# A change to a kernel

A Trainium2 kernel in raw Bass. Each change is traced through the code before it is run; then its result is given, and at the end why.

## The inputs

From the reference program:

~~~python
kernel_name = 'mk_gnn_ffn_d2_gnn_r8_62f190'
~~~

The reference program's inputs, by name, type and shape:

~~~text
x: float32 [6250, 256]
src: int32 [100000]
dst: int32 [100000]
edge_attr_256: float32 [100000, 256]
L0_gnn_W_f: float32 [256, 128]
L0_gnn_a_src_f: float32 [4, 32]
L0_gnn_a_dst_f: float32 [4, 32]
L0_gnn_b_f: float32 [128]
L0_gnn_W_b: float32 [256, 128]
L0_gnn_a_src_b: float32 [4, 32]
L0_gnn_a_dst_b: float32 [4, 32]
L0_gnn_b_b: float32 [128]
L0_gnn_W_fuse: float32 [256, 256]
L0_gnn_b_fuse: float32 [256]
L0_gnn_gamma: float32 [256]
L0_gnn_beta: float32 [256]
L0_gnn_run_mean: float32 [256]
L0_gnn_run_var: float32 [256]
L0_ffn_Wg: float32 [256, 8]
L0_ffn_bg: float32 [8]
L0_ffn_W1: float32 [8, 256, 512]
L0_ffn_b1: float32 [8, 512]
L0_ffn_W2: float32 [8, 512, 256]
L0_ffn_b2: float32 [8, 256]
L1_gnn_Wq: float32 [256, 256]
L1_gnn_bq: float32 [256]
L1_gnn_Wk: float32 [256, 256]
L1_gnn_bk: float32 [256]
L1_gnn_Wv: float32 [256, 256]
L1_gnn_bv: float32 [256]
L1_gnn_We: float32 [256, 256]
L1_gnn_Ws: float32 [256, 256]
L1_gnn_bs: float32 [256]
L1_ffn_W_fx: float32 [256, 512]
L1_ffn_b_fx: float32 [512]
L1_ffn_W_x: float32 [256, 512]
L1_ffn_b_x: float32 [512]
L1_ffn_W_slice: float32 [64, 64]
L1_ffn_b_slice: float32 [64]
L1_ffn_W_q: float32 [64, 64]
L1_ffn_W_k: float32 [64, 64]
L1_ffn_W_v: float32 [64, 64]
L1_ffn_W_out: float32 [512, 256]
L1_ffn_b_out: float32 [256]
L1_ffn_temperature: float32 [1, 8, 1, 1]
~~~

## The kernel

This version passes the check below. Parts that the changes do not touch are left out, as marked.

~~~python
import concourse.bass as bass
from concourse import mybir
from contextlib import ExitStack
FP32 = mybir.dt.float32
BF16 = mybir.dt.bfloat16
I32 = mybir.dt.int32
ALU = mybir.AluOpType
ACT = mybir.ActivationFunctionType
AX = mybir.AxisListType
P = 128
N, D = 6250, 256
E = 100000
NI = -(-N // P)
NG, GT = 7, 7
assert NG * GT == NI
B = 8
T = 784
EP = P * T
NBLK = T // B
LO = 64
# ... lines 21 to 24 left out
TW = 136
BIG = 1.0e30
LN_EPS = BN_EPS = 1e-5
EXP = 8
HID = 512
PARTS = (2, 3, 2)
# ... lines 31 to 35 left out
class Chip:
    def semaphores(self, phase, prefix):
        made = []
        def semaphore(name):
            made.append(self.nc.alloc_semaphore(prefix + name))
            return made[-1]
        def clear():
            self.nc.clear_and_free_semaphores(made)
            self.nc.all_engine_barrier()
        phase.callback(clear)
        return semaphore
# ... lines 47 to 63 left out
def over_groups(eng, prepare, step):
    prepare(0, 0)
    with eng.Fori(0, NG // 2) as i:
# ... lines 67 to 72 stand in the diff
    return [(p0, 112), (112, p1)]
def one_hots(c, oh, ol, t0, k):
    nc = c.nc
    digit = lambda q, n: c.dig[:, k, q, bass.ds(t0, B)].unsqueeze(1).to_broadcast([P, n, B])
    nc.vector.tensor_tensor(oh, c.places[:], digit(0, P), ALU.is_equal)
    return nc.vector.tensor_tensor(ol, c.places[:, 0:LO, :], digit(1, LO), ALU.is_equal)
def ends_of_segments(c, v, hist, offs, tmp, junk, base, ends):
    tt, ts = c.nc.vector.tensor_tensor, c.nc.vector.tensor_scalar
# ... lines 81 to 96 left out
def count_targets(c):
    nc, A = c.nc, c.A
    U = 2
    key, rec = c.key, c.rec
    with ExitStack() as s:
        sb = lambda n, shape, dt=FP32: s.enter_context(nc.sbuf_tensor(n, shape, dt))
# ... lines 103 to 106 left out
        with ExitStack() as s1:
            sb1 = lambda n, shape, dt=FP32: s1.enter_context(nc.sbuf_tensor(n, shape, dt))
            sem = c.semaphores(s1, "h_")
            pb = lambda n: s1.enter_context(nc.psum_tensor(n, [P, 512], FP32))
# ... lines 111 to 114 left out
            junk, tot, offs = sb1("h_junk", [P, P]), sb1("h_tot", [P, 1]), sb1("h_offs", [P, 1])
            zeros = c.ar[:].rearrange("p t h -> p (t h)")
# ... lines 117 to 123 left out
            xln = sb1("t_xln", [P, GT, D])
# ... lines 125 to 129 left out
            kz, kld, made, used, hd, hc, off, bd, rz, wr, ids, rd, rw, vs = (sem(n) for n in (
# ... lines 131 to 142 left out
            def _(sp):
# ... lines 144 to 153 left out
                for p0, p1 in slices_of(0, P - 1):
                    sp.dma_start(c.x[p0:p1, :], x[p0 * NI:p1 * NI, :].rearrange("(p i) d -> p (i d)", i=NI)).then_inc(x_in, 16)
# ... lines 156 to 164 left out
                for a in c.st:
                    sp.dma_start(a[0:EP, :].rearrange("(p t) w -> p (t w)", p=P), zeros).then_inc(rz, 16)
                sp.wait_ge(rd, 1)
                sp.dma_start(c.rec_d.rearrange("(p t) w -> p t w", p=P), rec[:]).then_inc(rw, 16)
# ... lines 169 to 183 left out
            def _(v):
# ... lines 185 to 204 left out
                def count(n):
# ... lines 206 to 232 left out
            def _(act):
# ... lines 234 to 244 left out
                def turned(g):
# ... lines 246 to 263 left out
            def _(pe):
                pe.wait_ge(const_made, 1)
                nc.tensor.matmul(psH[:, 0:LO], c.zrow[:, 0:P], c.zrow[:, 0:LO], start=True, stop=False)
                def count(n):
# ... lines 268 to 351 left out
        def rank_pass(k, rec_out):
            with ExitStack() as s2:
                sb2 = lambda n, shape, dt=FP32: s2.enter_context(nc.sbuf_tensor(f"s{k}_{n}", shape, dt))
                sem = c.semaphores(s2, f"s{k}_")
                pb = lambda n, shape=(P, 512), dt=FP32: s2.enter_context(nc.psum_tensor(f"s{k}_{n}", list(shape), dt))
# ... lines 357 to 362 left out
                rank = sb2("rank", [P, 3, B])
# ... lines 364 to 376 left out
                def _(sp):
                    with when(sp):
                        sp.sem_inc(rows_free, U)
                        with sp.Fori(0, NBLK // U) as i:
                            for u in range(U):
                                sp.wait_ge(sct[u], (i + 1) * (16 * B))
                                sp.sem_inc(rows_free, 1)
# ... lines 384 to 429 left out
                def _(act):
                    with when(act):
                        with act.Fori(0, NBLK // U) as i:
                            for u in range(U):
                                blk = i * U + u
                                act.wait_ge(tp, blk + 1)
                                nc.scalar.activation(oht[:, u, :, :].rearrange("p j n -> p (j n)"), psT[u][:, :],
                                                     ACT.Copy).then_inc(tpc, 1)
                                for j in range(B // 2):
                                    act.wait_ge(hu, (blk + U) * (B // 2) + j)
                                    nc.scalar.activation(tab[:, j, :], psH[:, 0:LO], ACT.Copy).then_inc(tbc, 1)
# ... lines 441 to 473 left out
                def _(pool):
                    with when(pool):
                        with pool.Fori(0, NBLK // U) as i:
                            for u in range(U):
                                pool.wait_ge(pd, i * U + u + 1)
                                c.alone(pool)
                                for j in range(B):
                                    pool.indirect_dma_start(rec_out, bass.IndirectOffsetOnAxis(ap=pos[:, u, j:j + 1], axis=0),
                                                            row[:, u, j, :], None).then_inc(sct[u], 16)
                        for u in range(U):
                            pool.wait_ge(sct[u], 16 * B * (NBLK // U))
        rank_pass(0, c.rec_d)
def exchange(c, v, src, dst, k, j):
    tt = c.nc.vector.tensor_tensor
# ... lines 488 to 496 left out
        last = tt(large, lo, hi, ALU.max)
    elif j == 1 or groups == 1 or blocks == 2:
        split = lambda a: a.rearrange("p (m d g) j -> p m d g j", d=2, g=groups)
        whole = dst[:]
        turned = lambda at, step: bass.AP(whole.tensor, at, [whole.ap[0]] + [
# ... lines 502 to 504 left out
        last = tt(turned(j, n - j), trim(lo), trim(hi), ALU.max)
# ... lines 506 to 514 left out
        last = exchange(c, v, cur, other, k, 1 << e)
        cur, other = other, cur
    return cur, other, last
def target_logits(c):
    nc = c.nc
    tab = c.t1
    with ExitStack() as s:
        sb = lambda n, shape, dt=FP32: s.enter_context(nc.sbuf_tensor(f"a0_{n}", shape, dt))
        sem = c.semaphores(s, "a0_")
        val = sb("val", [P, T, 4])
        first = sb("first", [P, TW])
        rl, fg, vl = (sem(n) for n in ("rl", "fg", "vl"))
        block = s.enter_context(nc.Block())
        keys = c.rec[:, :, 0]
        @block.sync
        def _(sp):
            sp.dma_start(c.rec[:], c.rec_d.rearrange("(p t) w -> p t w", p=P)).then_inc(rl, 16)
            sp.dma_start(val[:], c.st[0][0:EP, :].rearrange("(p t) w -> p t w", p=P)).then_inc(vl, 16)
            sp.wait_ge(vl, 16)
        @block.gpsimd
        def _(pool):
            pool.wait_ge(rl, 16)
            c.alone(pool)
            pool.indirect_dma_start(first[:], None, tab, bass.IndirectOffsetOnAxis(ap=c.rec[:, 0, 0:1], axis=0)).then_inc(fg, 16)
            pool.wait_ge(fg, 16)
# ... lines 540 to 554 left out
def graph_passes(c):
# ... lines 556 to 561 left out
    with ExitStack() as s:
        sb = lambda n, shape, dt=FP32: s.enter_context(nc.sbuf_tensor(f"g_{n}", shape, dt))
        sem = c.semaphores(s, "g_")
# ... lines 565 to 576 left out
        spare = [s.enter_context(nc.psum_tensor(f"g_spare{n}", [P, 512], FP32)) for n in range(2)]
        oh, ol = sb("oh", [P, U, P, B], BF16), sb("ol", [P, U, LO, B], BF16)
        hist, tmp, base = sb("hist", [P, LO]), sb("tmp", [P, LO]), sb("base", [P, LO])
        junk, tot, offs, ends = sb("junk", [P, P]), sb("tot", [P, 1]), sb("offs", [P, 1]), sb("ends", [P, 2, LO], I32)
# ... lines 581 to 592 left out
        block = s.enter_context(nc.Block())
# ... lines 594 to 868 left out
def order_attributes(c):
    nc, A = c.nc, c.A
    U = 2
    with ExitStack() as s:
        sb = lambda n, shape, dt=FP32: s.enter_context(nc.sbuf_tensor("o_" + n, shape, dt))
        sem = c.semaphores(s, "o_")
        idx, rows = sb("idx", [P, U, B, 4], I32), sb("rows", [P, U, B, D])
        staged, so0, so1, g0, g1, free = (sem(n) for n in ("staged", "so0", "so1", "g0", "g1", "free"))
        so, got = [so0, so1], [g0, g1]
        block = s.enter_context(nc.Block())
        @block.gpsimd
        def _(pool):
            with pool.If(c.flag_on(pool) > 0):
                with pool.Fori(0, NBLK // U) as i:
                    for u in range(U):
                        pool.wait_ge(free, i * U + u + 1)
                        c.alone(pool)
                        nc.gpsimd.tensor_copy(idx[:, u], c.rec[:, bass.ds((i * U + u) * B, B), :]).then_inc(staged, 1)
                        pool.wait_ge(staged, i * U + u + 1)
                        c.alone(pool)
                        for j in range(B):
                            pool.indirect_dma_start(rows[:, u, j, :], None, A["edge_attr_256"],
                                                    bass.IndirectOffsetOnAxis(ap=idx[:, u, j, 2:3], axis=0)).then_inc(got[u], 16)
        @block.sync
        def _(sp):
            with sp.If(c.flag_on(sp) > 0):
                sp.sem_inc(free, U)
                with sp.Fori(0, NBLK // U) as i:
                    for u in range(U):
                        sp.wait_ge(got[u], (i + 1) * (16 * B))
                        sp.dma_start(c.ea_sorted.rearrange("(p t) w -> p (t w)", p=P)[:, bass.ds((i * U + u) * (B * D), B * D)],
                                     rows[:, u, :, :]).then_inc(so[u], 16)
                        sp.wait_ge(so[u], (i + 1) * 16)
                        sp.sem_inc(free, 1)
def edge_pass(c):
# ... lines 904 to 907 left out
    with ExitStack() as s:
        sb = lambda n, shape, dt=FP32: s.enter_context(nc.sbuf_tensor(f"e1_{n}", shape, dt))
        sem = c.semaphores(s, "e1_")
        pb = lambda n: s.enter_context(nc.psum_tensor(f"e1_{n}", [P, 512], FP32))
# ... lines 912 to 919 left out
        wv, before = sb("wv", [P, B, D]), sb("before", [P, D])
        st = sb("st", [P, U, B, SW])
        ld, gq0, gq1, eg0, eg1, used, exd, cwd, dnd, std, so0, so1, free, dump, tp, tcp, ep, ed = (
            sem(n) for n in ("ld", "gq0", "gq1", "eg0", "eg1", "used", "exd", "cwd", "dnd", "std", "so0",
                             "so1", "free", "dump", "tp", "tcp", "ep", "ed"))
# ... lines 925 to 928 left out
        block = s.enter_context(nc.Block())
        nrows = B // 2 * 16
        @block.sync
        def _(sp):
# ... lines 933 to 938 left out
            def load_attributes(b, u):
                at_ = bass.ds(b * (B * D), B * D)
                rows = lambda a: a.rearrange("(p t) w -> p (t w)", t=T)[:, at_]
# ... lines 942 to 1115 left out
def join_tails(c, layer, other_loads=None):
# ... lines 1117 to 1120 left out
    with ExitStack() as s:
        sb = lambda n, shape, dt=FP32: s.enter_context(nc.sbuf_tensor(f"j{layer}_{n}", shape, dt))
        sem = c.semaphores(s, f"j{layer}_")
        pb = lambda n: s.enter_context(nc.psum_tensor(f"j{layer}_{n}", [P, 512], FP32))
        nxt = sb("nxt", [P, nd], I32)
        last, opened, key, first, before = (sb(n, [P, nd]) for n in ("last", "open", "key", "first", "before"))
        same, pen = sb("same", [P, nd, P]), sb("pen", [P, nd, P])
# ... lines 1128 to 1130 left out
        none, nth, kidx, rowof, rowto = sb("none", [P, nd]), sb("nth", [P, 1]), sb("kidx", [P, nd], I32), sb("rowof", [P, nd], I32), sb("rowto", [P, nd], I32)
# ... lines 1132 to 1140 left out
        keyed, found, fetched, counted, weighed, powers, joined, stored = (sem(n) for n in (
            "keyed", "found", "fetched", "counted", "weighed", "powers", "joined", "stored"))
        block = s.enter_context(nc.Block())
        @block.sync
        def _(sp):
            sp.wait_ge(nz, 1)
            firsts = (c.rec_d.rearrange("(p t) w -> p t w", t=T)[:, 0, 0:1], c.first_s)
            for d in range(nd):
                with nc.allow_non_contiguous_dma("one word of each partition's first record"):
                    sp.dma_start(nxt[0:P - 1, d:d + 1], firsts[d][1:P, :]).then_inc(nl, 16)
            if other_loads is not None:
                other_loads(sp)
            sp.wait_ge(nl, 16 * nd)
# ... lines 1154 to 1245 left out
        def _(act):
            act.wait_ge(xd, 1)
            nc.scalar.activation(fac[:], fac[:], ACT.Exp).then_inc(fd, 1)
            act.wait_ge(weighed, 1)
            nc.scalar.activation(both[:].rearrange("p n d h -> p (n d h)"), both[:].rearrange("p n d h -> p (n d h)"),
                                 ACT.Exp).then_inc(powers, 1)
# ... lines 1252 to 1265 left out
def combine_directions(c):
    nc, A = c.nc, c.A
    HH, ROW = 4, P + 8
    with ExitStack() as s:
        sb = lambda n, shape, dt=FP32: s.enter_context(nc.sbuf_tensor(f"c0_{n}", shape, dt))
        sem = c.semaphores(s, "c0_")
        pb = lambda n: s.enter_context(nc.psum_tensor(f"c0_{n}", [P, 512], FP32))
        endn = sb("endn", [P, 2, NI], I32)
        rows, own = sb("rows", [P, 2, 2, GT, ROW]), sb("own", [P, 2, 2, GT, TW])
# ... lines 1275 to 1282 left out
        ends_in, ld, var_in, var_out, ready, shift, shifted = (sem(n) for n in (
# ... lines 1284 to 1286 left out
        block = s.enter_context(nc.Block())
# ... lines 1288 to 1309 left out
        def _(pool):
            pool.wait_ge(ends_in, 32)
            for g in range(NG):
                if g >= 2:
                    pool.wait_ge(used, g - 1)
                c.alone(pool)
                for d in range(2):
                    for j in range(GT):
                        pool.indirect_dma_start(rows[:, g % 2, d, j, :], None, c.state0[d][0:EP + 1, :],
                                                bass.IndirectOffsetOnAxis(ap=endn[:, d, g * GT + j:g * GT + j + 1], axis=0)
                                                ).then_inc(got[g % 2], 16)
# ... lines 1321 to 1379 left out
            def step(g, par, ahead):
                if ahead:
                    weigh(g + 1, 1 - par)
                fuse(g)
# ... lines 1384 to 1393 left out
            def step(g, par, ahead):
                if ahead:
                    exps(g + 1, 1 - par)
                for j in range(GT):
                    act.wait_ge(tr, g * GT + j + 1)
                    nc.scalar.activation(cT[:, :, j * P:(j + 1) * P],
                                         psT[j % 2][:, 0:2 * P].rearrange("p (k n) -> p k n", k=2), ACT.Copy).then_inc(tc, 1)
# ... lines 1401 to 1428 left out
def normalize_group(c, v, w, xln, g, vin, root, xr):
    layernorm_stats(c, v, w, lambda j: c.x[:, bass.ds((g * GT + j) * D, D)], GT, vin, root, g + 1)
    for j in range(GT):
        c.nc.vector.tensor_scalar(xln[:, j, 0:D], c.x[:, bass.ds((g * GT + j) * D, D)], w["mv"][:, j, 0:1],
                                  w["rstd"][:, j:j + 1], ALU.subtract, ALU.mult).then_inc(xr, 1)
# ... lines 1434 to 1448 left out
def experts(c):
# ... lines 1450 to 1452 left out
    with ExitStack() as s:
        sb = lambda n, shape, dt=FP32: s.enter_context(nc.sbuf_tensor("m_" + n, shape, dt))
        sem = c.semaphores(s, "m_")
        pb = lambda n: s.enter_context(nc.psum_tensor("m_" + n, [P, 512], FP32))
# ... lines 1457 to 1461 left out
        xln = part(0, 2 * GT * D).rearrange("p (u j d) -> p u j d", u=2, j=GT)
# ... lines 1463 to 1471 left out
        gate, rank = sb("gate", [P, GT, EXP]), sb("rank", [P, GT, EXP])
        gt, eq = sb("gt", [P, GT, EXP, EXP]), sb("eq", [P, GT, EXP, EXP])
        lower = sb("lower", [P, EXP, EXP])
        mask = [sb(f"mask{n}", [P, EXP, k * GT]) for n, k in enumerate(PARTS)]
        pref = [sb(f"pref{n}", [P, EXP, k * GT]) for n, k in enumerate(PARTS)]
        again = [sb(f"again{n}", [P, EXP, k * GT]) for n, k in enumerate(PARTS)]
        val = sb("val", [P, EXP, max(PARTS) * GT])
        top, both = sb("top", [P, max(PARTS) * GT]), sb("both", [P, max(PARTS) * GT])
        cnt, tilef, begin, base = (sb(n, [P, EXP]) for n in ("cnt", "tilef", "begin", "base"))
        tilei = sb("tilei", [P, EXP], I32)
        count_up = sb("count_up", [P, NT])
# ... lines 1483 to 1489 stand in the diff
        xtd, xtc, hd, hb, gl, htd, htc, yd, yb, fu = (sem(n) for n in (
            "xtd", "xtc", "hd", "hb", "gl", "htd", "htc", "yd", "yb", "fu"))
        sc, fg = [sem(f"sc{r}") for r in range(4)], [sem(f"fg{r}") for r in range(4)]
        lx, st = [sem(f"lx{r}") for r in range(R3)], [sem(f"st{r}") for r in range(R3)]
        block = s.enter_context(nc.Block())
        col = lambda i: c.x[:, i * D:(i + 1) * D]
        first_col = [sum(PARTS[:n]) * GT for n in range(len(PARTS) + 1)]
        part_of_tile = lambda t: max(n for n in range(len(PARTS)) if TILES[n] <= t)
        at_slot = lambda i, k: bass.IndirectOffsetOnAxis(ap=slot[:, i, k:k + 1], axis=0)
# ... lines 1499 to 1502 left out
        def _(sp):
            sp.dma_start(wg[:], A["L0_ffn_Wg"].rearrange("(k p) n -> p k n", p=P)).then_inc(ld, 16)
            sp.dma_start(bg[:], row_bcast(A["L0_ffn_bg"], 0, EXP)).then_inc(ld, 16)
# ... lines 1506 to 1512 left out
            def load(t):
                n = part_of_tile(t)
                if t == TILES[n]:
                    for r in range(4):
                        sp.wait_ge(sc[r], 32 * of_ring(first_col[n + 1], r, 4))
# ... lines 1518 to 1520 left out
            def store(t):
                sp.wait_ge(yb, t + 1)
                sp.dma_start(tile_rows(c.ys, t), rows_out[:, t % R3, :]).then_inc(st[t % R3], 16)
            sp.wait_ge(ldw, 64 * EXP)
            sp.wait_ge(md, NG)
# ... lines 1526 to 1535 left out
        def _(pool):
# ... lines 1537 to 1541 left out
            for n in range(len(PARTS)):
                nc.gpsimd.memset(again[n][:, :, 0:1], 0.0)
            nc.gpsimd.affine_select(out=lower[:], in_=lower[:], compare_op=ALU.is_gt, fill=0.0, base=0,
                                    pattern=[[1, EXP], [-1, EXP]], channel_multiplier=0).then_inc(lw, 1)
            for i in range(NI):
                pool.wait_ge(rowr, i + 1)
# ... lines 1548 to 1554 stand in the diff
                for i in range(first_col[n], first_col[n + 1]):
                    if i >= 4:
                        pool.wait_ge(fu, i - 3)
                        c.alone(pool)
                    for k in range(2):
                        pool.indirect_dma_start(got[:, i % 4, k, :], None, c.ys[n], at_slot(i, k)).then_inc(fg[i % 4], 16)
        @block.vector
        def _(v):
            tt, ts, copy = nc.vector.tensor_tensor, nc.vector.tensor_scalar, nc.vector.tensor_copy
            def normalize(g):
# ... lines 1565 to 1577 left out
                for j in js:
                    ts(xln[:, g % 2, j - g * GT, :], col(j), mv[:, j, 0:1], rstd[:, j:j + 1],
                       ALU.subtract, ALU.mult).then_inc(xr, 1)
            def choose(g):
# ... lines 1582 to 1598 left out
                ts(mask[n][:, :, o:o + GT].rearrange("p e i -> p i e"), rank[:], 1.5, None, ALU.is_lt).then_inc(md, 1)
            def slots(n):
# ... lines 1601 to 1639 left out
            def place(i):
                if i >= 4:
                    v.wait_ge(sc[i % 4], 32 * (i // 4))
                ts(placed[:, i % 4, :], col(i), mv[:, i, 0:1], rstd[:, i:i + 1], ALU.subtract, ALU.mult).then_inc(rowr, 1)
            def finish(i):
                v.wait_ge(fg[i % 4], 32 * (i // 4 + 1))
                tt(col(i), got[:, i % 4, 0, :], col(i), ALU.add)
                v.drain()
                tt(col(i), got[:, i % 4, 1, :], col(i), ALU.add).then_inc(fu, 1)
            v.wait_ge(lw, 1)
            v.wait_ge(ld, 32)
# ... lines 1651 to 1673 left out
            v.wait_ge(ready, len(PARTS))
            turned_rows(0)
            for t in range(NT + 2):
# ... lines 1677 to 1690 left out
                if t < NI - first_col[1]:
                    place(first_col[1] + t)
                for n in range(len(PARTS) - 1):
# ... lines 1694 to 1701 stand in the diff
            for g in range(NG):
                act.wait_ge(vin, g + 1)
                nc.scalar.activation(rstd[:, g * GT:(g + 1) * GT], rstd[:, g * GT:(g + 1) * GT], ACT.Sqrt).then_inc(root, 1)
# ... lines 1705 to 1721 left out
        def _(pe):
            mm, turn = nc.tensor.matmul, nc.tensor.transpose
            pe.wait_ge(ld, 32)
            def count(n):
                pe.wait_ge(cd, n + 1)
                mm(psHT[0][:, 0:EXP], c.triT[:], cnt[:], start=True, stop=True)
                mm(psHT[0][:, EXP:2 * EXP], c.one[:, 0:1].to_broadcast([P, P]), cnt[:], start=True, stop=True).then_inc(off, 1)
# ... lines 1729 to 1756 left out
            pe.wait_ge(ready, len(PARTS))
            expert = {}
            turn_rows(0)
            for t in range(NT + 2):
# ... lines 1761 to 1778 left out
                if t >= 2:
# ... lines 1780 to 1783 left out
                    for k in range(HC):
                        last = mm(psY[y % 2][:, 0:D], hT[:, y % 2, k, :], w2[:, bass.ds(expert[y] * (HC * D) + k * D, D)],
                                  start=(k == 0), stop=(k == HC - 1))
# ... lines 1787 to 1792 stand in the diff
        pb = lambda n: s.enter_context(nc.psum_tensor("q_" + n, [P, 512], FP32))
        wall, ball = sb("w", [P, 2, 4 * D]), sb("b", [P, 4 * D])
        w = {"stats": sb("st", [P, GT, 6]), "mv": sb("mv", [P, GT, 2]), "rstd": sb("rs", [P, GT])}
        xln, xT = sb("xln", [P, GT, D]), sb("xT", [P, 2, 2, GT * P])
        start, slots = sb("start", [P, NI], I32), sb("slots", [P, 3, NI], I32)
        some, rank, zeros, ids = (sb(n, [P, NI]) for n in ("some", "rank", "zeros", "ids"))
        tot, offs = sb("tot", [P, 1]), sb("offs", [P, 2])
        psN = pb("psN")
        qrow, kvrow, srow = sb("qrow", [P, 2, GT, D]), sb("kvrow", [P, 2, GT, 2 * D]), sb("srow", [P, GT, D])
        twice = sb("twice", [P, 2, GT, 2, D])
        psT = [pb("psT0"), pb("psT1")]
        psO = [[pb(f"psO{r}{n}") for n in range(2)] for r in range(2)]
        ld, vin, root, xr, tr, tc, mm, od, rows, st0, st1 = (sem(n) for n in (
            "ld", "vin", "root", "xr", "tr", "tc", "mm", "od", "rows", "st0", "st1"))
        starts_in, counted, summed, slots_made, numbered, twice_free, sc0, sc1, ends_in, turned = (sem(n) for n in (
            "starts_in", "counted", "summed", "slots_made", "numbered", "twice_free", "sc0", "sc1", "ends_in", "turned"))
# ... lines 1809 to 1814 stand in the diff
            for n, (wn, bn) in enumerate((("Wq", "bq"), ("Wk", "bk"), ("Wv", "bv"), ("Ws", "bs"))):
# ... lines 1816 to 1821 stand in the diff
            sp.sem_inc(st1, 16)
            def step(g, par, ahead):
                sp.wait_ge(rows, g + 1)
                sp.dma_start(c.kv.rearrange("(p i) w -> p (i w)", i=NI)[:, bass.ds(g * (2 * GT * D), 2 * GT * D)],
                             kvrow[:, par]).then_inc(st[par], 16)
            over_groups(sp, lambda g, par: None, step)
# ... lines 1828 to 1837 stand in the diff
            pool.wait_ge(slots_made, 1)
            for g in range(NG):
                for j in range(GT):
# ... lines 1841 to 1843 left out
                    pool.indirect_dma_start(pairs, at_slot(0, i), twice[:, g % 2, j, :, :].rearrange("p r d -> p (r d)"),
                                            None).then_inc(sc[g % 2], 16)
                    for n in range(1, 3):
                        pool.indirect_dma_start(c.q, at_slot(n, i), twice[:, g % 2, j, 0, :], None).then_inc(sc[g % 2], 16)
                if g:
                    pool.wait_ge(sc[1 - g % 2], 3 * GT * 16 * ((g - 1) // 2 + 1))
                    pool.sem_inc(twice_free, 1)
            pool.wait_ge(sc[(NG - 1) % 2], 3 * GT * 16 * ((NG - 1) // 2 + 1))
# ... lines 1852 to 1890 stand in the diff
                    prepare(g + 1, 1 - par)
                v.wait_ge(st[par], turns(g, par, 16))
                v.wait_ge(q_free, g + 1)
                for j in range(GT):
                    v.wait_ge(mm, g * GT + j + 1)
                    o = psO[j % 2]
                    tt(qrow[:, par, j, :], o[0][:, 0:D], ball[:, 0:D], ALU.add).then_inc(q_biased, 1)
# ... lines 1898 to 1909 stand in the diff
                act.wait_ge(vin, g + 1)
                nc.scalar.activation(w["rstd"][:], w["rstd"][:], ACT.Sqrt).then_inc(root, 1)
# ... lines 1912 to 1915 left out
            def prepare(g, par):
                root_of(g)
                for j in range(GT):
                    turned_rows(g, par, j)
            def step(g, par, ahead):
# ... lines 1921 to 1926 stand in the diff
                    act.wait_ge(q_biased, g * GT + j + 1)
                    last = nc.scalar.activation(twice[:, par, j, :, :], qrow[:, par, j, :].unsqueeze(1).to_broadcast([P, 2, D]),
                                                ACT.Copy, scale=float(C) ** -0.5)
                    last.then_inc(q_copied, 1)
# ... lines 1931 to 1943 stand in the diff
                    pe.wait_ge(tc, g * GT + j - 1)
                for k in range(2):
                    last = nc.tensor.transpose(psT[j % 2][:, k * P:(k + 1) * P], xln[:, j, k * P:(k + 1) * P], c.ident[:])
                last.then_inc(tr, 1)
# ... lines 1948 to 1953 stand in the diff
                    pe.wait_ge(od, g * GT + j + (1 if j else 2))
                    for n in range(2):
                        for k in range(2):
                            last = nc.tensor.matmul(psO[j % 2][n][:, :], xT[:, par, k, j * P:(j + 1) * P],
                                                    wall[:, k, n * 512:(n + 1) * 512], start=(k == 0), stop=(k == 1))
                    last.then_inc(mm, 1)
                    if ahead and j:
                        turn(g + 1, j - 1)
                if ahead:
# ... lines 1963 to 2012 stand in the diff
    nc, A = c.nc, c.A
    ones = D
    XW = D + 1
    with ExitStack() as s:
        sb = lambda n, shape, dt=FP32: s.enter_context(nc.sbuf_tensor("f_" + n, shape, dt))
        sem = c.semaphores(s, "f_")
# ... lines 2019 to 2026 left out
        ld = sem("ld")
        def loads(sp):
            f = "L1_ffn_"
            sp.dma_start(wx[:], A[f + "W_x"].rearrange("(k p) n -> p k n", p=P)).then_inc(ld, 16)
            sp.dma_start(wfx[:], A[f + "W_fx"].rearrange("(k p) n -> p k n", p=P)).then_inc(ld, 16)
            sp.dma_start(wsl[:], A[f + "W_slice"]).then_inc(ld, 16)
            for n, name in enumerate(("W_q", "W_k", "W_v")):
                sp.dma_start(wqkv[:, n, :], A[f + name]).then_inc(ld, 16)
            sp.dma_start(wout[:], A[f + "W_out"].rearrange("(h c) n -> c h n", c=SC)).then_inc(ld, 16)
            with nc.allow_non_contiguous_dma("biases one word per partition"):
                sp.dma_start(bx[:], A[f + "b_x"].rearrange("(h c) -> c h", c=SC)).then_inc(ld, 16)
            sp.dma_start(bsl[:], row_bcast(A[f + "b_slice"], 0, SG)).then_inc(ld, 16)
            sp.dma_start(bfx[:], A[f + "b_fx"].rearrange("(a n) -> a n", a=1).to_broadcast([SG, 512])).then_inc(ld, 16)
            sp.dma_start(bout[:], row_bcast(A[f + "b_out"], 0, D)).then_inc(ld, 16)
            sp.dma_start(temp[:], A[f + "temperature"].rearrange("a h b c -> a (h b c)").to_broadcast([P, SH])).then_inc(ld, 16)
            sp.dma_start(endn[:], c.ends[0][1][0:NI * P].rearrange("(p i) -> p i", i=NI)).then_inc(ld, 16)
        join_tails(c, 1, loads)
        with ExitStack() as s1:
# ... lines 2045 to 2050 left out
            def _(sp):
                sp.wait_ge(ld, 208)
            @block.tensor
            def _(pe):
                pe.wait_ge(ld, 208)
# ... lines 2056 to 2068 left out
            def _(act):
                act.wait_ge(t1, 1)
                for q in range(4):
                    last = nc.scalar.activation(wxT[:, 2 * q:2 * q + 2, :, :].rearrange("p a b c -> p (a b c)"),
                                                psA[q][0:SC, :], ACT.Copy)
                last.then_inc(t1c, 1)
            @block.vector
            def _(v):
                tt, ts = nc.vector.tensor_tensor, nc.vector.tensor_scalar
                v.wait_ge(ld, 208)
# ... lines 2079 to 2092 left out
        xln, xT = sb("xln", [P, 2, GT, XW]), sb("xT", [P, 2, GT * P])
        real = sb("real", [P, NI])
        sums = sb("sums", [P, SQ, XW])
        with ExitStack() as s2:
            sb2 = lambda n, shape, dt=FP32: s2.enter_context(nc.sbuf_tensor("f2_" + n, shape, dt))
# ... lines 2098 to 2105 left out
            ri, one, vin, root, xr, tr, tc, lg, lgd, ex, exd, wd, wr, wrc, acc, st, sd = (sem("2" + n) for n in (
# ... lines 2107 to 2113 left out
            def _(sp):
                sp.sem_inc(st[0], 16)
                sp.sem_inc(st[1], 16)
                def step(g, par, ahead):
                    sp.wait_ge(wrc, (g + 1) * GT)
                    sp.dma_start(c.wT[:, bass.ds(g * (SQ * GT * P), SQ * GT * P)], wtT[:, par]).then_inc(st[par], 16)
                over_groups(sp, lambda g, par: None, step)
                sp.wait_ge(st[0], 16 * (NG // 2 + 2))
                sp.wait_ge(st[1], 16 * (NG // 2 + 1))
            @block.gpsimd
            def _(pool):
                nc.gpsimd.iota(real[:], [[1, NI]], base=0, channel_multiplier=NI,
                               allow_small_or_imprecise_dtypes=True).then_inc(ri, 1)
                for g in range(NG):
                    if g >= 2:
                        pool.wait_ge(sent_used, g - 1)
                    c.alone(pool)
                    for j in range(GT):
                        pool.indirect_dma_start(sent[:, g % 2, j, :], None, c.state1[0:EP + 1, :], bass.IndirectOffsetOnAxis(
                            ap=endn[:, g * GT + j:g * GT + j + 1], axis=0)).then_inc(sent_in[g % 2], 16)
            @block.vector
            def _(v):
# ... lines 2136 to 2163 left out
                def prepare(g, par):
                    receive(g, par)
                    normalize_group(c, v, w, xln[:, par], g, vin, root, xr)
                    logits(g, par)
# ... lines 2168 to 2188 left out
            def _(act):
# ... lines 2190 to 2192 left out
                def prepare(g, par):
                    root_and_copies(c, act, w, g, vin, root, tr, tc, psT, xT)
                    exps(g, par)
                def step(g, par, ahead):
                    if ahead:
                        root_and_copies(c, act, w, g + 1, vin, root, tr, tc, psT, xT)
                    act.wait_ge(st[par], turns(g, par, 16))
                    for j in range(GT):
                        act.wait_ge(wr, g * GT + j + 1)
                        nc.scalar.activation(wtT[:, par, :, j * P:(j + 1) * P],
                                             psT[j % 2][:, :].rearrange("p (q n) -> p q n", q=SQ), ACT.Copy).then_inc(wrc, 1)
                    if ahead:
                        exps(g + 1, 1 - par)
                over_groups(act, prepare, step)
            @block.tensor
            def _(pe):
# ... lines 2209 to 2214 left out
                def prepare(g, par):
                    transposes(c, pe, xln[:, par], g, xr, tr, tc, psT)
                    for j in range(GT):
                        pe.wait_ge(tc, g * GT + j + 1)
                        pe.wait_ge(lgd, g * GT + j + (1 if j else 2))
                        for k in range(2):
                            last = mm(psL[j % 2][:, :], xT[:, k, j * P:(j + 1) * P], wc[:, k, :], start=(k == 0), stop=(k == 1))
                        last.then_inc(lg, 1)
# ... lines 2223 to 2245 left out
        with ExitStack() as s3:
# ... lines 2247 to 2316 left out
            def _(act):
                act.wait_ge(back, 5)
                nc.scalar.activation(f3(at[:]), f3(at[:]), ACT.Exp).then_inc(mv, 1)
            @block.vector
            def _(v):
# ... lines 2322 to 2346 left out
                tt(at[:], h3(ps[7][0:SG, :]), hsc(mx[:]), ALU.subtract).then_inc(back, 1)
# ... lines 2348 to 2362 left out
        with ExitStack() as s4:
# ... lines 2364 to 2367 left out
            def _(sp):
                full = (P - 1) * NI
                rows = c.out[0:full, :].rearrange("(p i) d -> p (i d)", i=NI)
                stores = 0
                for g in range(NG):
                    sp.wait_ge(od, (g + 1) * GT)
                    cols = slice(g * GT * D, (g + 1) * GT * D)
                    for p0, p1 in slices_of(0, P - 1):
                        sp.dma_start(rows[p0:p1, cols], c.x[p0:p1, cols]).then_inc(so, 16)
# ... lines 2377 to 2387 left out
            def _(pe):
                for g in range(NG):
                    pe.wait_ge(lw[g % 2], 16 * (g // 2 + 1))
                    for j in range(GT):
                        t = g * GT + j
                        if g:
                            pe.wait_ge(od, t - GT + 1)
                        for q in range(SQ):
                            last = nc.tensor.matmul(psO[j][:, 0:D], wtT[:, g % 2, q, j * P:(j + 1) * P], ow[:, q, :],
                                                    start=(q == 0), stop=(q == SQ - 1))
                        last.then_inc(mmd, 1)
            @block.vector
            def _(v):
                tt = nc.vector.tensor_tensor
                for g in range(NG):
                    xg = c.x[:, g * GT * D:(g + 1) * GT * D].rearrange("p (i d) -> p i d", d=D)
                    tt(xg, xg, bout[:].unsqueeze(1).to_broadcast([P, GT, D]), ALU.add)
                    v.drain()
                    for j in range(GT):
                        v.wait_ge(mmd, g * GT + j + 1)
                        xj = c.x[:, (g * GT + j) * D:(g * GT + j + 1) * D]
                        tt(xj, psO[j][:, 0:D], xj, ALU.add).then_inc(od, 1)
def build(nc, A, out):
# ... lines 2411 to 2414 left out
    c.rec_d, c.key_s, c.first_s = dram("rec_d", (EP, 4), I32), dram("key_s", (EP,), I32), dram("first_s", (P, 1), I32)
# ... lines 2416 to 2421 left out
    c.xs, c.ys = ([dram(f"{w}{n}", ((TILES[n + 1] - TILES[n]) * P, D)) for n in range(len(PARTS))] for w in ("xs", "ys"))
    c.kv, c.q = dram("kv", (NI * P, 512)), dram("q", (4 * NI * P + 2, D))
    with ExitStack() as s:
        sb = lambda n, shape, dt=FP32: s.enter_context(nc.sbuf_tensor(n, shape, dt))
        c.x = sb("x", [P, NI * D])
        c.ident, c.tri, c.triT, c.cols = (sb(n, [P, P]) for n in ("ident", "tri", "triT", "cols"))
        c.identb, c.colsb = sb("identb", [P, P], BF16), sb("colsb", [P, P], BF16)
        c.zrow, c.one = sb("zrow", [P, 2 * D]), sb("one", [P, 1])
# ... lines 2430 to 2432 left out
        edges = s.enter_context(ExitStack())
        se = lambda n, shape, dt=FP32: edges.enter_context(nc.sbuf_tensor(n, shape, dt))
        c.key, c.dig, c.places = se("key", [P, 2, T], I32), se("dig", [P, 2, 2, T + B], BF16), se("places", [P, P, B], BF16)
        c.nid, c.rec, c.sep, c.ar = se("nid", [P, LO]), se("rec", [P, T, 4], I32), se("sep", [P, T]), se("ar", [P, T, 4])
        c.dst_of, c.src_of = se("dst_of", [P, T], I32), se("src_of", [P, T], I32)
        count_targets(c)
        target_logits(c)
        graph_passes(c)
# ... lines 2441 to 2453 stand in the diff
        slice_attention(c)
_INS = [
    'x', 'src', 'dst', 'edge_attr_256', 'L0_gnn_W_f',
# ... lines 2457 to 2479 left out
~~~

## The check

Each version is built for the chip and then run in the instruction-level simulator with its race detector on. The run must end, and the outputs must be finite and agree with the reference within bounds. A version can fail by a data race, a semaphore race, a deadlock, NaN or inf, wrong values, a read of memory that it has not written, or a refusal by the build. The simulator fills memory that was never written with NaN and refuses most reads of bytes that still belong to an earlier tile.

## Change 1, to the kernel above

~~~diff
--- before.py
+++ after.py
@@ -67,6 +67,10 @@
         for par in range(2):
             step(i * 2 + par, par, True)
     step(NG - 1, 0, False)
+def each_group(prepare, step):
+    prepare(0, 0)
+    for g in range(NG):
+        step(g, g % 2, g + 1 < NG)
 def turns(g, par, k):
     return (g // 2 + 1) * k if isinstance(g, int) else (g - par) * (k // 2) + k
 def slices_of(p0, p1):
@@ -1483,7 +1487,7 @@
         cmp = sb("cmp", [P, NT, EXP])
         which = sb("which", [P, NT])
         table = sb("table", [P, NT], I32)
-        slot = sb("slot", [P, NI, 2], I32)
+        slot = c.slot
         psX, psH, psHT, psY = ([pb(f"ps{n}{k}") for k in range(2)] for n in ("X", "H", "HT", "Y"))
         ld, ldw, lw, vin, root, xr, tr, tc, gd, md, cd, off, ready, rowr = (sem(n) for n in (
             "ld", "ldw", "lw", "vin", "root", "xr", "tr", "tc", "gd", "md", "cd", "off", "ready", "rowr"))
@@ -1548,7 +1552,7 @@
                 c.alone(pool)
                 for k in range(2):
                     pool.indirect_dma_start(c.xs[part_of_col(i)], at_slot(i, k), placed[:, i % 4, :], None).then_inc(sc[i % 4], 16)
-            for n in range(len(PARTS)):
+            for n in range(len(PARTS) - 1):
                 for r in range(R3):
                     pool.wait_ge(st[r], 16 * of_ring(TILES[n + 1], r, R3))
                 c.alone(pool)
@@ -1694,8 +1698,6 @@
                     i = first_col[n] + t - TILES[n + 1] - 6
                     if first_col[n] <= i < first_col[n + 1]:
                         finish(i)
-            for i in range(first_col[-2], NI):
-                finish(i)
             v.drain()
         @block.scalar
         def _(act):
@@ -1787,6 +1789,8 @@
                     last.then_inc(yd, 1)
 def layer1_tables(c):
     nc, A = c.nc, c.A
+    late = sum(PARTS[:-1]) * GT
+    assert NI - late == 2 * GT
     with ExitStack() as s:
         sb = lambda n, shape, dt=FP32: s.enter_context(nc.sbuf_tensor("q_" + n, shape, dt))
         sem = c.semaphores(s, "q_")
@@ -1809,6 +1813,11 @@
         q_biased, q_copied, q_free = sem("q_biased"), sem("q_copied"), sem("q_free")
         sc = [sc0, sc1]
         st = [st0, st1]
+        prev = sb("prev", [P, 1], I32)
+        prev_set, edges_in, opened, opened_sum, late_added = (sem(n) for n in (
+            "prev_set", "edges_in", "opened", "opened_sum", "late_added"))
+        late_in = [sem(f"late_in{n}") for n in range(GT)]
+        picked = [twice[:, 1], kvrow[:, 1].rearrange("p j (r d) -> p j r d", r=2)]
         block = s.enter_context(nc.Block())
         @block.sync
         def _(sp):
@@ -1816,6 +1825,11 @@
                 sp.dma_start(wall[:, :, n * D:(n + 1) * D], A["L1_gnn_" + wn].rearrange("(k p) n -> p k n", p=P)).then_inc(ld, 16)
                 sp.dma_start(ball[:, n * D:(n + 1) * D], row_bcast(A["L1_gnn_" + bn], 0, D)).then_inc(ld, 16)
             sp.dma_start(start[:], c.ends[0][0][0:NI * P].rearrange("(p i) -> p i", i=NI)).then_inc(starts_in, 16)
+            records = c.rec_d.rearrange("(p t) w -> p t w", p=P)
+            sp.dma_start(c.rec[:], records).then_inc(edges_in, 16)
+            sp.wait_ge(prev_set, 1)
+            with nc.allow_non_contiguous_dma("one word of each partition's last record"):
+                sp.dma_start(prev[1:P, :], records[0:P - 1, T - 1, 0:1]).then_inc(edges_in, 16)
             sp.dma_start(c.q[0:1, :], c.zrow[0:1, 0:D]).then_inc(ends_in, 16)
             sp.dma_start(c.q[4 * NI * P + 1:4 * NI * P + 2, :], c.zrow[0:1, 0:D]).then_inc(ends_in, 16)
             sp.sem_inc(st0, 16)
@@ -1828,10 +1842,15 @@
             sp.wait_ge(st0, 16 * (NG // 2 + 2))
             sp.wait_ge(st1, 16 * (NG // 2 + 1))
             sp.wait_ge(ends_in, 32)
+            sp.wait_ge(edges_in, 32)
         @block.gpsimd
         def _(pool):
             nc.gpsimd.iota(ids[:], [[1, NI]], base=0, channel_multiplier=NI,
                            allow_small_or_imprecise_dtypes=True).then_inc(numbered, 1)
+            for n in range(NI - late):
+                for k in range(2):
+                    pool.indirect_dma_start(picked[n // GT][:, n % GT, k, :], None, c.ys[-1], bass.IndirectOffsetOnAxis(
+                        ap=c.slot[:, late + n, k:k + 1], axis=0)).then_inc(late_in[n // 2], 16)
             pairs = c.q.rearrange("(r two) d -> r (two d)", two=2)
             at_slot = lambda n, i: bass.IndirectOffsetOnAxis(ap=slots[:, n, i:i + 1], axis=0)
             pool.sem_inc(twice_free, 2)
@@ -1852,39 +1871,71 @@
         @block.vector
         def _(v):
             tt, ts = nc.vector.tensor_tensor, nc.vector.tensor_scalar
-            nc.vector.memset(zeros[:], 0.0)
-            v.wait_ge(starts_in, 16)
-            ts(some[:], start[:], EP, None, ALU.is_lt)
-            v.drain()
-            nc.vector.tensor_tensor_scan(rank[:], some[:], zeros[:], 0.0, ALU.add, ALU.add)
-            v.drain()
-            nc.vector.tensor_copy(tot[:], rank[:, NI - 1:NI]).then_inc(counted, 1)
-            v.drain()
-            tt(rank[:], rank[:], some[:], ALU.subtract)
-            v.wait_ge(summed, 1)
-            nc.vector.tensor_copy(offs[:], psN[:, 0:2])
-            v.wait_ge(numbered, 1)
-            v.drain()
-            ts(rank[:], rank[:], offs[:, 0:1], None, ALU.add)
-            ts(ids[:], ids[:], offs[:, 1:2], None, ALU.add)
-            v.drain()
-            tt(ids[:], ids[:], rank[:], ALU.subtract)
-            v.drain()
-            tt(rank[:], rank[:], ids[:], ALU.subtract)
-            v.drain()
-            tt(rank[:], rank[:], some[:], ALU.mult)
-            v.drain()
-            tt(rank[:], rank[:], ids[:], ALU.add)
-            v.drain()
-            ts(slots[:, 0, :], rank[:], 2.0, 1.0, ALU.mult, ALU.add)
-            ts(slots[:, 1, :], rank[:], 4.0, 4.0, ALU.mult, ALU.add)
-            ts(slots[:, 2, :], rank[:], 4.0, 1.0, ALU.mult, ALU.add).then_inc(slots_made, 1)
-            v.wait_ge(ld, 128)
-            tt(wall[:, :, 2 * D:3 * D], wall[:, :, 2 * D:3 * D], wall[:, :, D:2 * D], ALU.subtract)
-            tt(ball[:, 2 * D:3 * D], ball[:, 2 * D:3 * D], ball[:, D:2 * D], ALU.subtract).then_inc(turned, 1)
-            v.drain()
+            nc.vector.memset(prev[:], -1).then_inc(prev_set, 1)
+            def rank_rows():
+                nc.vector.memset(zeros[:], 0.0)
+                v.wait_ge(starts_in, 16)
+                ts(some[:], start[:], EP, None, ALU.is_lt)
+                v.drain()
+                nc.vector.tensor_tensor_scan(rank[:], some[:], zeros[:], 0.0, ALU.add, ALU.add)
+                v.drain()
+                nc.vector.tensor_copy(tot[:], rank[:, NI - 1:NI]).then_inc(counted, 1)
+                v.drain()
+                tt(rank[:], rank[:], some[:], ALU.subtract)
+                v.wait_ge(summed, 1)
+                nc.vector.tensor_copy(offs[:], psN[:, 0:2])
+                v.wait_ge(numbered, 1)
+                v.drain()
+                ts(rank[:], rank[:], offs[:, 0:1], None, ALU.add)
+                ts(ids[:], ids[:], offs[:, 1:2], None, ALU.add)
+                v.drain()
+                tt(ids[:], ids[:], rank[:], ALU.subtract)
+                v.drain()
+                tt(rank[:], rank[:], ids[:], ALU.subtract)
+                v.drain()
+                tt(rank[:], rank[:], some[:], ALU.mult)
+                v.drain()
+                tt(rank[:], rank[:], ids[:], ALU.add)
+                v.drain()
+                ts(slots[:, 0, :], rank[:], 2.0, 1.0, ALU.mult, ALU.add)
+                ts(slots[:, 1, :], rank[:], 4.0, 4.0, ALU.mult, ALU.add)
+                ts(slots[:, 2, :], rank[:], 4.0, 1.0, ALU.mult, ALU.add).then_inc(slots_made, 1)
+                v.wait_ge(ld, 128)
+                tt(wall[:, :, 2 * D:3 * D], wall[:, :, 2 * D:3 * D], wall[:, :, D:2 * D], ALU.subtract)
+                tt(ball[:, 2 * D:3 * D], ball[:, 2 * D:3 * D], ball[:, D:2 * D], ALU.subtract).then_inc(turned, 1)
+                v.drain()
+            def add_late(n):
+                v.wait_ge(late_in[n // 2], 64)
+                xn, rows_n = c.x[:, (late + n) * D:(late + n + 1) * D], picked[n // GT][:, n % GT]
+                tt(xn, rows_n[:, 0, :], xn, ALU.add)
+                v.drain()
+                tt(xn, rows_n[:, 1, :], xn, ALU.add).then_inc(late_added, 1)
+            def segments_of_edges():
+                v.wait_ge(edges_in, 32)
+                k = c.rec[:, :, 0]
+                spare = srow[:].rearrange("p i d -> p (i d)")
+                opens, none, count = spare[:, 0:T], spare[:, T:2 * T], xln[:].rearrange("p i d -> p (i d)")[:, 0:T]
+                nc.vector.memset(none, 0.0)
+                nc.vector.memset(c.same[:, 0:1], 0.0)
+                tt(c.same[:, 1:T], k[:, 1:T], k[:, 0:T - 1], ALU.is_equal)
+                tt(opens[:, 1:T], k[:, 1:T], k[:, 0:T - 1], ALU.not_equal)
+                tt(opens[:, 0:1], k[:, 0:1], prev[:], ALU.not_equal)
+                v.drain()
+                nc.vector.tensor_tensor_scan(count, opens, none, 0.0, ALU.add, ALU.add)
+                ts(c.sep[:], c.same[:], 1.0, BIG, ALU.subtract, ALU.mult)
+                v.drain()
+                nc.vector.tensor_copy(tot[:], count[:, T - 1:T]).then_inc(opened, 1)
+                v.wait_ge(opened_sum, 1)
+                nc.vector.tensor_copy(offs[:, 0:1], psN[:, 2:3])
+                v.drain()
+                ts(count, count, offs[:, 0:1], 2.0, ALU.add, ALU.mult)
+                v.drain()
+                tt(c.q_of[:], count[:, 0:T:2], c.same[:, 1:T:2], ALU.subtract)
+                v.drain()
             def prepare(g, par):
                 normalize_group(c, v, w, xln, g, vin, root, xr)
+                if g == 0:
+                    rank_rows()
             def step(g, par, ahead):
                 if ahead:
                     v.wait_ge(tr, (g + 1) * GT)
@@ -1898,12 +1949,16 @@
                     tt(kvrow[:, par, j, 0:D], o[0][:, D:2 * D], ball[:, D:2 * D], ALU.add)
                     tt(kvrow[:, par, j, D:2 * D], o[1][:, 0:D], ball[:, 2 * D:3 * D], ALU.add)
                     tt(srow[:, j, :], o[1][:, D:2 * D], ball[:, 3 * D:4 * D], ALU.add).then_inc(od, 1)
+                    if g == 0:
+                        add_late(2 * j)
+                        add_late(2 * j + 1)
                 v.drain()
                 v.sem_inc(rows, 1)
                 xg = c.x[:, bass.ds(g * (GT * D), GT * D)]
                 tt(xg, xg, srow[:].rearrange("p i d -> p (i d)"), ALU.add)
                 v.drain()
-            over_groups(v, prepare, step)
+            each_group(prepare, step)
+            segments_of_edges()
         @block.scalar
         def _(act):
             def root_of(g):
@@ -1921,6 +1976,8 @@
                 if ahead:
                     root_of(g + 1)
                 act.wait_ge(twice_free, g + 1)
+                if g == 1:
+                    act.wait_ge(late_added, NI - late)
                 for j in range(GT):
                     if ahead:
                         turned_rows(g + 1, 1 - par, j)
@@ -1931,13 +1988,9 @@
                 act.wait_ge(q_copied, (g + 1) * GT)
                 act.sem_inc(q_free, 1)
             act.sem_inc(q_free, 2)
-            over_groups(act, prepare, step)
+            each_group(prepare, step)
         @block.tensor
         def _(pe):
-            pe.wait_ge(counted, 1)
-            nc.tensor.matmul(psN[:, 0:1], c.triT[:], tot[:], start=True, stop=True)
-            nc.tensor.matmul(psN[:, 1:2], c.one[:, 0:1].to_broadcast([P, P]), tot[:], start=True, stop=True).then_inc(summed, 1)
-            pe.wait_ge(turned, 1)
             def turn(g, j):
                 pe.wait_ge(xr, g * GT + j + 1)
                 if j >= 2:
@@ -1948,6 +2001,10 @@
             def prepare(g, par):
                 for j in range(GT):
                     turn(g, j)
+                pe.wait_ge(counted, 1)
+                nc.tensor.matmul(psN[:, 0:1], c.triT[:], tot[:], start=True, stop=True)
+                nc.tensor.matmul(psN[:, 1:2], c.one[:, 0:1].to_broadcast([P, P]), tot[:], start=True, stop=True).then_inc(summed, 1)
+                pe.wait_ge(turned, 1)
             def step(g, par, ahead):
                 pe.wait_ge(tc, (g + 1) * GT)
                 for j in range(GT):
@@ -1963,50 +2020,8 @@
                     turn(g + 1, GT - 1)
             pe.sem_inc(od, 2)
             over_groups(pe, prepare, step)
-def reload_edges(c):
-    nc = c.nc
-    with ExitStack() as s:
-        sb = lambda n, shape, dt=FP32: s.enter_context(nc.sbuf_tensor("r_" + n, shape, dt))
-        sem = c.semaphores(s, "r_")
-        opens, zeros, count = (sb(n, [P, T]) for n in ("opens", "zeros", "count"))
-        prev, tot, offs = sb("prev", [P, 1], I32), sb("tot", [P, 1]), sb("offs", [P, 1])
-        psN = s.enter_context(nc.psum_tensor("r_psN", [P, 512], FP32))
-        rl, prev_set, counted, summed = (sem(n) for n in ("ld", "prev_set", "counted", "summed"))
-        block = s.enter_context(nc.Block())
-        @block.sync
-        def _(sp):
-            rows = c.rec_d.rearrange("(p t) w -> p t w", p=P)
-            sp.dma_start(c.rec[:], rows).then_inc(rl, 16)
-            sp.wait_ge(prev_set, 1)
-            with nc.allow_non_contiguous_dma("one word of each partition's last record"):
-                sp.dma_start(prev[1:P, :], rows[0:P - 1, T - 1, 0:1]).then_inc(rl, 16)
-            sp.wait_ge(rl, 32)
-        @block.vector
-        def _(v):
-            nc.vector.memset(prev[:], -1).then_inc(prev_set, 1)
-            nc.vector.memset(zeros[:], 0.0)
-            v.wait_ge(rl, 32)
-            k = c.rec[:, :, 0]
-            nc.vector.memset(c.same[:, 0:1], 0.0)
-            nc.vector.tensor_tensor(c.same[:, 1:T], k[:, 1:T], k[:, 0:T - 1], ALU.is_equal)
-            nc.vector.tensor_tensor(opens[:, 1:T], k[:, 1:T], k[:, 0:T - 1], ALU.not_equal)
-            nc.vector.tensor_tensor(opens[:, 0:1], k[:, 0:1], prev[:], ALU.not_equal)
-            v.drain()
-            nc.vector.tensor_tensor_scan(count[:], opens[:], zeros[:], 0.0, ALU.add, ALU.add)
-            nc.vector.tensor_scalar(c.sep[:], c.same[:], 1.0, BIG, ALU.subtract, ALU.mult)
-            v.drain()
-            nc.vector.tensor_copy(tot[:], count[:, T - 1:T]).then_inc(counted, 1)
-            v.wait_ge(summed, 1)
-            nc.vector.tensor_copy(offs[:], psN[:, 0:1])
-            v.drain()
-            nc.vector.tensor_scalar(count[:], count[:], offs[:, 0:1], 2.0, ALU.add, ALU.mult)
-            v.drain()
-            nc.vector.tensor_tensor(c.q_of[:], count[:, 0:T:2], c.same[:, 1:T:2], ALU.subtract)
-            v.drain()
-        @block.tensor
-        def _(pe):
-            pe.wait_ge(counted, 1)
-            nc.tensor.matmul(psN[:, 0:1], c.triT[:], tot[:], start=True, stop=True).then_inc(summed, 1)
+            pe.wait_ge(opened, 1)
+            nc.tensor.matmul(psN[:, 2:3], c.triT[:], tot[:], start=True, stop=True).then_inc(opened_sum, 1)
 SH, SG, SC = 8, 64, 64
 SQ = SH * SG // P
 def slice_attention(c):
@@ -2441,13 +2456,13 @@
         join_tails(c, 0)
         edges.close()
         combine_directions(c)
+        c.slot = sb("slot", [P, NI, 2], I32)
         experts(c)
-        layer1_tables(c)
         edges = s.enter_context(ExitStack())
         se = lambda n, shape, dt=FP32: edges.enter_context(nc.sbuf_tensor(n, shape, dt))
         c.rec, c.sep, c.same = se("rec1", [P, T, 4], I32), se("sep1", [P, T]), se("same1", [P, T])
         c.q_of = se("q_of", [P, T // 2], I32)
-        reload_edges(c)
+        layer1_tables(c)
         order_attributes(c)
         edge_pass(c)
         edges.close()
~~~

### Trace

1. The hunks in diff order.
- `each_group` is added: an unrolled Python loop with integer g.
- `experts`: `slot` becomes `c.slot`.
- `experts`, Pool: the wait on `st` and the gathers run only for parts 0 and 1.
- `experts`, Vector: the trailing `finish(i)` for columns 35 to 48 goes.
- `layer1_tables` gains `late`, `prev`, semaphores `prev_set`, `edges_in`, `opened`, `opened_sum`, `late_added`, `late_in0..6`, and the `picked` views over `twice[:, 1]` and `kvrow[:, 1]`.
- Sync loads `c.rec` and `prev`. Pool gathers 28 row sets.
- Vector moves the ranking after the first normalisation, then adds `add_late` and `segments_of_edges`.
- Scalar waits on `late_added` at g = 1. PE moves the psN matmuls and adds one into column 2.
- `reload_edges` goes. `build` allocates `c.slot` and the edge tensors earlier.

2. Column arithmetic. PARTS is (2, 3, 2) and GT is 7, so `first_col` is 0, 14, 35, 49 and `late` is 35. `NI - late` is 14 and the assertion holds. The n loop of 14 fills `picked[0]` for n = 0..6 and `picked[1]` for n = 7..13. Each target `[:, n % GT, k, :]` is [P, 256], the row width of `c.ys[-1]`. `kvrow[:, 1]` is [P, 7, 512] and splits into [P, 7, 2, 256]. The columns match the removed `finish(i)` for i = 35..48.

3. Do the remaining parts still finish inside `experts`? For n = 1, i = 14 + t - TILES[2] - 6 must reach 34, so t must reach TILES[2] + 26. The loop goes to NT + 1. The last part holds 14 × 2 = 28 full tiles of rows at least, so NT + 1 is at least TILES[2] + 29. All of columns 14..34 finish, and Pool's `fu` waits lie below 35.

4. Who now waits for the stores of the last part's ys? The removed trip of `for n in range(len(PARTS))` was Pool's `pool.wait_ge(st[r], 16 * of_ring(TILES[3], r, R3))`. The stores are Sync's `sp.dma_start(tile_rows(c.ys, t), ...).then_inc(st[t % R3], 16)`. If nothing else waits for the final R3 of them, their increments are unordered with `clear_and_free_semaphores` and the new gather may read ys early; the Trainium skill's DMA page says only the full count of the completion semaphore shows that data landed. The end of Sync's program, lines 1526 to 1535, is left out. Printed Sync programs such as that of `layer1_tables` end with their own store waits, but that does not settle this one. It stays an open risk, not a finding.

5. `c.slot` lifetime. It is allocated in the outer stack before `experts` and lives past it. Vector writes it under `slot = c.slot`; `rowr` covers it in `experts`, and the phase end has `all_engine_barrier`. The gather at the start of `layer1_tables` reads columns 35..48 with the same offsets and the same ys part as before. No other writer is printed.

6. New gathers on Pool. They follow an iota into `ids`, which shares no bytes with them. No `c.alone(pool)` stands in front; its body is left out. In the printed programs it follows a Pool wait, and these gathers have none in front. Each `late_in[n // 2]` receives 2 columns × 2 k × 16 = 64, and `v.wait_ge(late_in[n // 2], 64)` takes the full total, so no partial count passes.

7. Can anything else touch the landing buffers? `twice[:, 1]` is first written by Scalar in step g = 1, after `act.wait_ge(late_added, NI - late)` = 14. `add_late` runs as 2j and 2j+1 for j = 0..6, 14 increments, each on the second add that reads the row. `kvrow[:, 1]` is written by Vector at g = 1, after its own reads, with `v.drain()` at the end of step 0. Sync stores parity 1 only after `rows` reaches 2. Pool scatters `twice[:, g % 2]` for g = 1 after it was copied. Closed.

8. Does the `late_added` wait close a cycle? Vector's step 0 needs `mm` 1..7, `tr`, `root` and `q_free`. Scalar supplies `root` for group 1, the transposed copies and `q_copied` in its step 0. PE's step 0, with `turn(1, j - 1)`, needs `tc` from that same Scalar step. Pool issues the gathers before any wait. Scalar blocks only in step 1, after all this is available. No cycle.

9. `c.x` ordering. `add_late` writes columns 35..48, that is groups 5 and 6. Group 5 is normalised in Vector's step 4 and its `xg` residual added in step 5. Both are later on Vector with drains between. Between the two adds of one column stands `v.drain()`. Step 0's `xg` add touches columns 0..6 only.

10. Reordered ranking. Vector: `normalize_group(0)` needs Scalar's root(0), then increments `xr` seven times. PE `prepare` turns seven blocks, which need `xr` and `tc`, then waits `counted`. Vector's `rank_rows` makes `counted`, waits `summed`, makes `turned`. PE waits `turned` before step 0, so `wall` is reduced before use. Neither side waits for something behind itself. Pool's `slots_made` arrives later but nothing before it needs Pool beyond `numbered`, issued first.

11. Loop form. `each_group` passes g = 0..6, parity 0,1,0,1,0,1,0, ahead false only at 6. That is the sequence of `over_groups`, whose PE and Sync copies remain. `turns` takes its integer branch: 16, 16, 32, 32, 48, 48, 64, matching the `st` counts with the initial 16. `bass.ds` with integers already occurs in `step(NG - 1, ...)`.

12. Sync order. `c.rec` is loaded, then `prev_set` is awaited; Vector's first instruction sets it. The DMA then overwrites rows 1..127 of `prev`, so the memset is ordered before it and row 0 keeps -1. `edges_in` totals 32, and both Vector and Sync wait for 32. Later stores of `ends_in` and `sem_inc(st0/st1)` are not held by a cycle.

13. Scratch in `segments_of_edges`. `srow` has 7 × 256 = 1792 words and 2T is 1568; `xln` has 1792 and T is 784. The last read of `srow` precedes a drain. PE's last read of `xln` is the turn of group 6, which precedes the group 6 matmuls that Vector awaited through `mm`. Closed. `opens` is written over 0..783 and `none` zeroed, then drained before the scan. `c.same` is complete before `c.sep` reads it.

14. psN. PE writes column 2 with `start=True` after `opened`. By the Trainium skill's PSUM page that clears bits of the bank, not data, and Vector had already copied `psN[:, 0:2]`. Vector reads column 2 after `opened_sum`. `tot` is rewritten after PE's earlier reads, known through `summed`. `offs[:, 0:1]` is reused after its users. Banks: psN 1, psT 2, psO 4, total 7 of 8.

15. Space. Layer tensors come to about 114 KB: wall 8192, ball 4096, xln 7168, xT 14336, qrow 14336, kvrow 28672, srow 7168, twice 28672, small ones near 1.8 KB. Edge tensors add 12544 + 3136 + 3136 + 1568 = 20384. `c.x` and visible constants are about 54.8 KB. The sum is near 190 KB against about 208 KiB. Three base lines are left out, but the margin is about 22 KB. The later phases gain only the 392 bytes of `slot`; their full totals cannot be formed.

16. Weighing. Every printed dependence closes. The riskiest new access is the gather from `c.ys[-1]`, whose ordering needs Sync's own final `st` waits in unprinted lines; of the landing buffers, `twice[:, 1]` is closed by `act.wait_ge(late_added, NI - late)` and `kvrow[:, 1]` by Vector's own `v.drain()`. The forecast is a pass, with a race on `st` or ys as the main alternative.

Verdict before the run: it passes the check (chance of passing: 77 in 100).

### Result

The version passed the check. It also gave the right result on a Trainium2 chip.

## Why change 1 passed

A near version failed with a semaphore race:

~~~text
SemaphoreRace: DVE (I-28038) waits for semaphore $130 q_late_in0 >= 32, which can be met by Pool (I-27305) (incremented it to 16), Pool (I-27308) (incremented it to 32) and also by Pool (I-27377) (incremented it to 208), Pool (I-27380) (incremented it to 224): on hardware the wait may pass after either.
~~~

From that version to this one:

~~~diff
--- before.py
+++ after.py
@@ -1817,5 +1817,5 @@
         prev_set, edges_in, opened, opened_sum, late_added = (sem(n) for n in (
             "prev_set", "edges_in", "opened", "opened_sum", "late_added"))
-        late_in = [sem("late_in0"), sem("late_in1")]
+        late_in = [sem(f"late_in{n}") for n in range(GT)]
         picked = [twice[:, 1], kvrow[:, 1].rearrange("p j (r d) -> p j r d", r=2)]
         block = s.enter_context(nc.Block())
@@ -1851,5 +1851,5 @@
                 for k in range(2):
                     pool.indirect_dma_start(picked[n // GT][:, n % GT, k, :], None, c.ys[-1], bass.IndirectOffsetOnAxis(
-                        ap=c.slot[:, late + n, k:k + 1], axis=0)).then_inc(late_in[n % 2], 16)
+                        ap=c.slot[:, late + n, k:k + 1], axis=0)).then_inc(late_in[n // 2], 16)
             pairs = c.q.rearrange("(r two) d -> r (two d)", two=2)
             at_slot = lambda n, i: bass.IndirectOffsetOnAxis(ap=slots[:, n, i:i + 1], axis=0)
@@ -1906,5 +1906,5 @@
                 v.drain()
             def add_late(n):
-                v.wait_ge(late_in[n % 2], 32 * (n // 2 + 1))
+                v.wait_ge(late_in[n // 2], 64)
                 xn, rows_n = c.x[:, (late + n) * D:(late + n + 1) * D], picked[n // GT][:, n % GT]
                 tt(xn, rows_n[:, 0, :], xn, ALU.add)
~~~

The place that could most easily have broken is the semaphore on the late gathers. Pool issues 28 indirect DMAs back to back, two for each of 14 columns, with no wait between them. The Trainium skill's DMA page says a shared queue does not order a DMA after an earlier DMA's write, and that two in flight on one semaphore can meet a wait before the earlier one has landed; it asks for one semaphore per in-flight slot.

Here `late_in = [sem(f"late_in{n}") for n in range(GT)]` makes seven semaphores. `.then_inc(late_in[n // 2], 16)` gives each 2 × 2 × 16 = 64, and `v.wait_ge(late_in[n // 2], 64)` asks for all of it, so no subset of the four gathers can meet it.

The near version used two semaphores through `late_in[n % 2]`. Each took 14 increments, 224 in all, while `32 * (n // 2 + 1)` asked for 32 first. The message says so: the wait on `q_late_in0 >= 32` can be met by Pool I-27305 and I-27308, and also by I-27377 and I-27380, which reached 208 and 224.

The landing buffers are held by `act.wait_ge(late_added, NI - late)` before Scalar writes `twice[:, 1]`, and by Vector's own `v.drain()` at the end of step 0 for `kvrow[:, 1]`.

The trace in hindsight. The forecast was right. Step 6 decided it: 64 is the full total of each `late_in`. Step 7 closes the buffers.
Step 12 states the order of the memset and the `prev` load correctly. One sentence of step 6 is false: "In the printed programs it follows a Pool wait". In `slice_attention` the Pool program issues an iota and then, for g = 0 and g = 1, calls `c.alone(pool)` with no Pool wait in front, since `pool.wait_ge(sent_used, g - 1)` stands under `if g >= 2`. The verdict did not rest on it.
Step 4's doubt about the last stores into ys rested on left-out lines of Sync; the simulator pass shows no race there. Step 6's remark on the missing `c.alone(pool)` was left open on a left-out body and raised no failure. Steps 3 and 15 also used totals with unprinted lines; the build accepted the space. The chip gave the right result in the run reported.

To carry over. When a change issues several DMAs without waits between them, check that each increment which a wait on their semaphore does not count is ordered after that wait or after the increments it counts; otherwise give each group its own semaphore.
